# A change to a kernel

A Trainium2 kernel in Tile for eight cores. Each change is traced through the code before it is run; then its result is given, and at the end why.

## The inputs

From the reference program:

~~~python
kernel_name = 'mk_prb_d1_jaxref_r8_8176f8'
~~~

The reference program's inputs, by name, type and shape, before any split over the cores:

~~~text
L0_attn_h: bfloat16 [4, 512, 128]
L0_attn_Wq: bfloat16 [128, 1024]
L0_attn_Wk: bfloat16 [128, 1024]
L0_attn_Wv: bfloat16 [128, 1024]
L0_attn_Wo: bfloat16 [1024, 128]
L0_attn_gamma: bfloat16 [128]
L0_attn_beta: bfloat16 [128]
L0_ffn_router_w: bfloat16 [8, 128]
L0_ffn_gate_w: bfloat16 [8, 128, 256]
L0_ffn_gate_b: bfloat16 [8, 256]
L0_ffn_up_w: bfloat16 [8, 128, 256]
L0_ffn_up_b: bfloat16 [8, 256]
L0_ffn_down_w: bfloat16 [8, 256, 128]
L0_ffn_down_b: bfloat16 [8, 128]
~~~

## The kernel

This version passes the check below.

~~~python
import math
from concourse import bass, mybir
from concourse.libnrt import (
    PhysicalAddress,
    get_dma_mask_from_physical,
    logical_to_physical_core_id,
)
FP32 = mybir.dt.float32
BF16 = mybir.dt.bfloat16
U32 = mybir.dt.uint32
ACT = mybir.ActivationFunctionType
OP = mybir.AluOpType
AX = mybir.AxisListType
CORES = 8
P = 128
D = 128
NH = 8
DH = 64
TOK = 512
NE = 8
LN_EPS = 1e-5
WARM = 8
SUM_MAX = 2.0**60
SUM_MIN = 2.0**-60
MANUAL = {mybir.EngineType.PE, mybir.EngineType.DVE, mybir.EngineType.Activation}
SCALE = 1.0 / math.sqrt(DH)
def input_shard_spec():
    return {
        "L0_attn_h": (("core_a", "core_b"), None, None),
    }
def _peer(arm, rank):
    logical = arm.logical - arm.logical % CORES + rank
    phys = logical_to_physical_core_id(logical, arm.node_id_4, trn_type="TRN2")
    return PhysicalAddress.from_phys(phys), get_dma_mask_from_physical(arm.pa.phys, phys)
def kernel(tc, ins, outs):
    from contextlib import ExitStack
    nc = tc.nc
    h = ins["L0_attn_h"]
    out = outs[0]
    groups = [list(range(CORES))]
    with ExitStack() as ctx:
        cp = ctx.enter_context(tc.sbuf_pool(name="const", bufs=1))
        fp = ctx.enter_context(tc.sbuf_pool(name="fall", bufs=2))
        wp = ctx.enter_context(tc.sbuf_pool(name="work", bufs=3))
        dp = ctx.enter_context(tc.tile_pool(name="dram", bufs=1, space=bass.MemoryType.DRAM))
        big = ctx.enter_context(tc.psum_pool(name="big", bufs=3))
        sm = ctx.enter_context(tc.psum_pool(name="sm", bufs=2))
        x = cp.tile([P, 4, D], BF16, name="x")
        nc.sync.dma_start(
            out=x[:].rearrange("p (f n) d -> p f (n d)", n=2),
            in_=h[0, :, :].rearrange("(f p n) d -> p f (n d)", f=2, n=2),
        )
        wk = cp.tile([P, 512], BF16, name="wk")
        wq = cp.tile([P, 512], BF16, name="wq")
        wv = cp.tile([P, 512], BF16, name="wv")
        wo = cp.tile([P, 4, D], BF16, name="wo")
        hs = nc.sync.partition_id() % 2
        nc.sync.dma_start(out=wk[:], in_=ins["L0_attn_Wk"][:, bass.ds(hs * 512, 512)])
        nc.sync.dma_start(out=wq[:], in_=ins["L0_attn_Wq"][:, bass.ds(hs * 512, 512)])
        nc.sync.dma_start(out=wv[:], in_=ins["L0_attn_Wv"][:, bass.ds(hs * 512, 512)])
        rw = cp.tile([NE, D], BF16, name="rw")
        nc.sync.dma_start(out=rw[:], in_=ins["L0_ffn_router_w"][:, :])
        gw = cp.tile([P, NE, 256], BF16, name="gw")
        uw = cp.tile([P, NE, 256], BF16, name="uw")
        dw = cp.tile([P, NE, 2, D], BF16, name="dw")
        gb = cp.tile([P, NE, 2], BF16, name="gb")
        ub = cp.tile([P, NE, 256], BF16, name="ub")
        db = cp.tile([P, D], BF16, name="db")
        gam = cp.tile([P, D], BF16, name="gam")
        nc.sync.dma_start(out=wo[:], in_=ins["L0_attn_Wo"][bass.ds(hs * 512, 512), :].rearrange("(c p) d -> p c d", p=P))
        nc.sync.dma_start(out=gw[:], in_=ins["L0_ffn_gate_w"].rearrange("e d f -> d e f"))
        nc.sync.dma_start(out=uw[:], in_=ins["L0_ffn_up_w"].rearrange("e d f -> d e f"))
        with nc.allow_non_contiguous_dma(reason="bias columns"):
            nc.sync.dma_start(out=gb[:], in_=ins["L0_ffn_gate_b"].rearrange("e (p c) -> p e c", c=2))
        nc.sync.dma_start(out=dw[:], in_=ins["L0_ffn_down_w"].rearrange("e (p c) d -> p e c d", c=2))
        nc.sync.dma_start(out=gam[:], in_=ins["L0_attn_gamma"][:].partition_broadcast(P))
        nc.scalar.preload_act_table_set("natural_log_exp_and_others")
        ident = cp.tile([P, P], BF16, name="ident")
        nc.vector.memset(ident[:], 0.0)
        ones = cp.tile([P, TOK], BF16, name="ones")
        nc.vector.memset(ones[:], 1.0)
        eps = cp.tile([P, 1], FP32, name="eps")
        nc.vector.memset(eps[:], LN_EPS)
        mhalf = cp.tile([P, 2], FP32, name="mhalf")
        nc.vector.memset(mhalf[:], -0.5)
        identf = cp.tile([P, P], FP32, name="identf")
        halfid = cp.tile([P, P], BF16, name="halfid")
        nc.gpsimd.affine_select(
            out=ident[:], in_=ident[:], compare_op=OP.not_equal, fill=1.0, base=0,
            pattern=[[-1, P]], channel_multiplier=1,
        )
        nc.gpsimd.memset(ub[:].bitcast(FP32), 0.0)
        nc.gpsimd.memset(db[:], 0.0)
        nc.sync.dma_start(out=db[32:33, :], in_=ins["L0_attn_beta"][:].unsqueeze(0))
        nc.sync.dma_start(out=ub[0:1, :, :], in_=ins["L0_ffn_up_b"][:, :].unsqueeze(0))
        nc.sync.dma_start(out=db[0:NE, :], in_=ins["L0_ffn_down_b"][:, :])
        hp = nc.gpsimd.partition_id() % 2
        hv = nc.vector.partition_id() % 2
        vaug = cp.tile([P, 4, NH, DH + 1], BF16, name="vaug")
        iota = cp.tile([P, 2, NE], FP32, name="iota")
        recv = cp.tile([P, CORES, 2 * D], BF16, name="recv")
        prcv = cp.tile([P, 2 * D + 2], BF16, name="prcv")
        warm = big.tile([P, 2, TOK], FP32, name="big")
        for _ in range(WARM):
            nc.tensor.matmul(warm[:, 0, :], lhsT=ones[:, 0:P], rhs=ones[:], start=True, stop=True)
        st = cp.tile([P, 4, 6], FP32, name="st")
        mv = cp.tile([P, 4, 3], FP32, name="mv")
        xn = cp.tile([P, 4, D], BF16, name="xn")
        xnT = cp.tile([P, TOK], BF16, name="xnT")
        for hf in range(2):
            for t in (2 * hf, 2 * hf + 1):
                nc.vector.bn_stats(st[:, t, :], x[:, t, :])
                nc.vector.bn_aggr(mv[:, t, 0:2], st[:, t, :])
            ts = slice(2 * hf, 2 * hf + 2)
            nc.scalar.activation(mv[:, ts, 2], mv[:, ts, 1], ACT.Ln, bias=eps[:, 0:1])
            nc.scalar.activation(mv[:, ts, 2], mv[:, ts, 2], ACT.Exp, scale=-0.5)
        rwT = cp.tile([P, NE], BF16, name="rwT")
        xT = cp.tile([P, 256], BF16, name="xT")
        xo = cp.tile([P, 2, D], BF16, name="xo")
        nc.gpsimd.tensor_copy(xo[:], x[:, bass.ds(hp * 2, 2), :])
        with tc.manual_schedule(engines=MANUAL):
            for t in range(4):
                nc.vector.tensor_scalar(
                    xn[:, t, :], x[:, t, :], mv[:, t, 0:1], mv[:, t, 2:3], OP.subtract, OP.mult
                )
            for hf in range(2):
                pt = sm.tile([P, 256], BF16, name="sm")
                for k, t in enumerate((2 * hf, 2 * hf + 1)):
                    nc.tensor.transpose(pt[:, k * P : (k + 1) * P], xn[:, t, :], ident[:])
                if hf == 0:
                    nc.scalar.copy(xnT[:, hf * 256 : (hf + 1) * 256], pt[:])
                else:
                    nc.vector.tensor_copy(xnT[:, hf * 256 : (hf + 1) * 256], pt[:])
            prt = big.tile([P, 256 + NE], BF16, name="big")
            nc.tensor.transpose(prt[:, 256 : 256 + NE], rw[:], ident[0:NE, 0:NE])
            for t in range(2):
                nc.tensor.transpose(prt[:, t * P : (t + 1) * P], xo[:, t, :], ident[:])
            nc.vector.tensor_copy(rwT[:], prt[:, 256 : 256 + NE])
            nc.vector.tensor_copy(xT[:], prt[:, 0:256])
        mvo = cp.tile([P, 2, 3], FP32, name="mvo")
        xnTo = cp.tile([P, 256], BF16, name="xnTo")
        nc.gpsimd.tensor_copy(identf[:], ident[:])
        nc.gpsimd.tensor_scalar(halfid[:], ident[:], 0.5, None, OP.mult)
        nc.gpsimd.memset(vaug[:, :, :, DH : DH + 1], 1.0)
        for e in range(NE):
            nc.gpsimd.memset(iota[:, :, e], float(e))
        nc.gpsimd.tensor_copy(mvo[:], mv[:, bass.ds(hp * 2, 2), :])
        nc.gpsimd.tensor_copy(xnTo[:], xnT[:, bass.ds(hp * 256, 256)])
        nc.gpsimd.memset(recv[:].bitcast(FP32), 0.0)
        raw = cp.tile([P, 3, NE], FP32, name="raw")
        lg = cp.tile([P, 2, NE], FP32, name="lg")
        top = cp.tile([P, 2, 8], FP32, name="top")
        idx = cp.tile([P, 2, 8], U32, name="idx")
        idxf = cp.tile([P, 2, 2], FP32, name="idxf")
        ex = cp.tile([P, 2, NE], FP32, name="ex")
        zs = cp.tile([P, 2], FP32, name="zs")
        m0 = cp.tile([P, 2, NE], FP32, name="m0")
        m1 = cp.tile([P, 2, NE], FP32, name="m1")
        pe = cp.tile([P, 2, NE], FP32, name="pe")
        ss = cp.tile([P, 2], FP32, name="ss")
        peT = cp.tile([P, 256], BF16, name="peT")
        nc.gpsimd.memset(peT[:], 0.0)
        nc.gpsimd.memset(peT[32:33, :], 1.0)
        pdr = dp.tile([NE, 256], BF16, name="pdr")
        pbc = cp.tile([P, NE, 256], BF16, name="pbc")
        xnp = cp.tile([P, NE, 256], BF16, name="xnp")
        gbf = cp.tile([P, NE, 2], FP32, name="gbf")
        def bc(ap):
            return ap.unsqueeze(2).to_broadcast([P, 2, NE])
        def router_raw():
            pl = sm.tile([P, 3, NE], FP32, name="sm")
            nc.tensor.matmul(pl[:, 2, :], lhsT=ones[:, 0:P], rhs=rwT[:], start=True, stop=True)
            for t in range(2):
                nc.tensor.matmul(pl[:, t, :], lhsT=xT[:, t * P : (t + 1) * P], rhs=rwT[:], start=True, stop=True)
            nc.vector.tensor_copy(raw[:], pl[:])
        def router_top():
            nc.gpsimd.tensor_tensor(m0[:], raw[:, 2:3, :].to_broadcast([P, 2, NE]), bc(mvo[:, :, 0]), OP.mult)
            nc.gpsimd.tensor_tensor(lg[:], raw[:, 0:2, :], m0[:], OP.subtract)
            for t in range(2):
                nc.vector.max(top[:, t, :], lg[:, t, :])
            for t in range(2):
                nc.vector.max_index(idx[:, t, :], top[:, t, :], lg[:, t, :])
            nc.vector.tensor_copy(idxf[:], idx[:, :, 0:2])
            nc.vector.tensor_tensor(m0[:], iota[:], idxf[:, :, 0:1].to_broadcast([P, 2, NE]), OP.is_equal)
            nc.vector.tensor_tensor(m1[:], iota[:], idxf[:, :, 1:2].to_broadcast([P, 2, NE]), OP.is_equal)
            nc.gpsimd.tensor_tensor(lg[:], lg[:], bc(top[:, :, 0]), OP.subtract)
            nc.gpsimd.tensor_tensor(lg[:], lg[:], bc(mvo[:, :, 2]), OP.mult)
            nc.gpsimd.tensor_tensor(m0[:], m0[:], m1[:], OP.add)
        def router_exp():
            nc.scalar.activation(ex[:], lg[:], ACT.Exp)
        def router_probs():
            nc.gpsimd.tensor_tensor(pe[:], ex[:], m0[:], OP.mult)
            nc.vector.reduce_sum(zs[:], ex[:], axis=AX.X)
            nc.vector.reduce_sum(ss[:], pe[:], axis=AX.X)
            nc.vector.scalar_tensor_tensor(ss[:], zs[:], 1e-9, ss[:], OP.mult, OP.add)
            nc.vector.reciprocal(ss[:], ss[:])
            nc.gpsimd.tensor_tensor(pe[:], pe[:], bc(ss[:]), OP.mult)
        def router_spread():
            ppt = sm.tile([NE, 256], FP32, name="sm")
            for t in range(2):
                nc.tensor.transpose(ppt[:, t * P : (t + 1) * P], pe[:, t, :], identf[:])
            nc.vector.tensor_copy(peT[0:NE, :], ppt[:])
            nc.sync.dma_start(out=pdr[:], in_=peT[0:NE, :])
            for q in range(2):
                es = slice(q * 4, q * 4 + 4)
                nc.sync.dma_start(
                    out=pbc[:, es, :].rearrange("p e t -> p (e t)"),
                    in_=pdr[es, :].rearrange("e t -> (e t)").partition_broadcast(P),
                )
            nc.gpsimd.tensor_copy(gbf[:], gb[:])
            for e in range(NE):
                nc.gpsimd.tensor_tensor(xnp[:, e, :], xnTo[:], pbc[:, e, :], OP.mult)
        qT = cp.tile([P, 4, TOK], BF16, name="qT")
        kT = cp.tile([P, 4, TOK], BF16, name="kT")
        at = cp.tile([P, 4, NH * DH], BF16, name="at")
        atT = cp.tile([P, 4, TOK], BF16, name="atT")
        rinv = cp.tile([P, NH, 4], FP32, name="rinv")
        pts = [cp.tile([P, 4, 2, TOK], BF16, name=f"pt{c}") for c in range(4)]
        def qk0():
            quarter = []
            for i in range(4):
                if i < 2:
                    quarter.append(sm.tile([P, 256], FP32, name="sm")[:])
                else:
                    quarter.append(big.tile([P, 2, TOK], FP32, name="big")[:, 0, 0:256])
            for i in range(4):
                cols = slice((i % 2) * 256, (i % 2) * 256 + 256)
                w, dst = ((wq, qT), (wk, kT))[i // 2]
                nc.tensor.matmul(quarter[i], lhsT=w[:, 0:P], rhs=xnT[:, cols], start=True, stop=True)
                if i % 2 == 0:
                    nc.scalar.copy(dst[:, 0, cols], quarter[i])
                else:
                    nc.vector.tensor_copy(dst[:, 0, cols], quarter[i])
        def project(w, dst, c):
            pq = sm.tile([P, TOK], FP32, name="sm")
            nc.tensor.matmul(pq[:], lhsT=w[:, c * P : (c + 1) * P], rhs=xnT[:], start=True, stop=True)
            nc.vector.tensor_copy(dst[:, c, :], pq[:])
        def vproj(t):
            pv = sm.tile([P, TOK], FP32, name="sm")
            nc.tensor.matmul(pv[:], lhsT=xnT[:, t * P : (t + 1) * P], rhs=wv[:], start=True, stop=True)
            nc.vector.tensor_copy(vaug[:, t, :, 0:DH], pv[:].rearrange("p (n d) -> p n d", n=NH))
        def scores(c, jc):
            ps = big.tile([P, 2, TOK], FP32, name="big")
            for k in range(2):
                r = slice(k * DH, (k + 1) * DH)
                nc.tensor.matmul(
                    ps[:, k, :], lhsT=kT[r, c, jc * P : (jc + 1) * P], rhs=qT[r, c, :],
                    start=True, stop=True,
                )
            nc.scalar.activation(pts[c][:, jc, :, :], ps[:], ACT.Exp, scale=SCALE)
        def pvmul(n):
            c, k = divmod(n, 2)
            po = sm.tile([P, 4, DH + 1], FP32, name="sm")
            for it in range(4):
                for jc in range(4):
                    nc.tensor.matmul(
                        po[:, it, :], lhsT=pts[c][:, jc, k, it * P : (it + 1) * P], rhs=vaug[:, jc, n, :],
                        start=jc == 0, stop=jc == 3,
                    )
            nc.vector.reciprocal(rinv[:, n, :], po[:, :, DH])
            nc.vector.tensor_mul(
                at[:, :, n * DH : (n + 1) * DH], po[:, :, 0:DH],
                rinv[:, n, :].unsqueeze(2).to_broadcast([P, 4, DH]),
            )
        def turn(c):
            pa = sm.tile([P, TOK], BF16, name="sm")
            for it in range(4):
                nc.tensor.transpose(pa[:, it * P : (it + 1) * P], at[:, it, c * P : (c + 1) * P], ident[:])
            nc.vector.tensor_copy(atT[:, c, :], pa[:])
        hT = cp.tile([P, NE, 2, 256], BF16, name="hT")
        pgs = {}
        def gate_up(e):
            if e == NE - 1:
                pair = [big.tile([P, 2, 2, 256], FP32, name="big") for _ in range(2)]
                pg = [pair[0][:, 0, :, :], pair[1][:, 0, :, :]]
            else:
                both = big.tile([P, 2, 2, 256], FP32, name="big")
                pg = [both[:, 0, :, :], both[:, 1, :, :]]
            for c in range(2):
                nc.tensor.matmul(pg[0][:, c, :], lhsT=gw[:, e, c::2], rhs=xnTo[:], start=True, stop=True)
            for c in range(2):
                nc.tensor.matmul(pg[1][:, c, :], lhsT=uw[:, e, c::2], rhs=xnp[:, e, :], start=True, stop=False)
                nc.tensor.matmul(pg[1][:, c, :], lhsT=ub[:, e, c::2], rhs=pbc[:, e, :], start=False, stop=True)
            pgs[e] = pg
        def hidden(e):
            pg = pgs.pop(e)
            sg = wp.tile([P, 2, 256], BF16, name="sg")
            for c in range(2):
                nc.scalar.activation(sg[:, c, :], pg[0][:, c, :], ACT.Silu, bias=gbf[:, e, c : c + 1])
                if e == NE - 1:
                    nc.vector.tensor_mul(hT[:, e, c, :], pg[1][:, c, :], sg[:, c, :])
            if e < NE - 1:
                nc.vector.tensor_mul(hT[:, e, :, :], pg[1], sg[:])
        def down(e):
            for c in range(2):
                for t in range(2):
                    nc.tensor.matmul(
                        pd[:, t, :], lhsT=hT[:, e, c, t * P : (t + 1) * P], rhs=dw[:, e, c, :],
                        start=False, stop=(e == NE - 1 and t == 1 and c == 1),
                    )
        good = cp.tile([P, 2], BF16, name="good")
        ext = cp.tile([P, 2], FP32, name="ext")
        flag = cp.tile([1, 1], U32, name="flag")
        def check_sums():
            sums = rinv[:].rearrange("p n t -> p (n t)")
            nc.vector.tensor_reduce(ext[:, 0:1], sums, axis=AX.X, op=OP.max)
            nc.vector.tensor_reduce(ext[:, 1:2], sums, axis=AX.X, op=OP.min)
            nc.vector.tensor_scalar(ext[:, 0:1], ext[:, 0:1], 1.0 / SUM_MIN, None, OP.is_le)
            nc.vector.scalar_tensor_tensor(
                good[:], ext[:, 1:2].to_broadcast([P, 2]), 1.0 / SUM_MAX, ext[:, 0:1].to_broadcast([P, 2]),
                OP.is_ge, OP.mult,
            )
            pc = sm.tile([P, 2], FP32, name="sm")
            nc.tensor.matmul(pc[:], lhsT=ones[:, 0:P], rhs=good[:], start=True, stop=True)
            nc.vector.tensor_copy(psend[:, 2 * D : 2 * D + 2], pc[:])
        psend = cp.tile([P, 2 * D + 2], BF16, name="psend")
        y = cp.tile([P, 2, D], FP32, name="y")
        with tc.manual_schedule(engines=MANUAL | {mybir.EngineType.Pool}):
            qk0()
            project(wk, kT, 1)
            project(wq, qT, 1)
            scores(0, 0)
            scores(0, 1)
            router_raw()
            vproj(0)
            scores(0, 2)
            scores(0, 3)
            vproj(1)
            router_top()
            vproj(2)
            vproj(3)
            scores(1, 0)
            router_exp()
            scores(1, 1)
            project(wk, kT, 2)
            project(wq, qT, 2)
            router_probs()
            scores(1, 2)
            scores(1, 3)
            pvmul(0)
            pvmul(1)
            scores(2, 0)
            scores(2, 1)
            router_spread()
            project(wk, kT, 3)
            project(wq, qT, 3)
            scores(2, 2)
            scores(2, 3)
            turn(0)
            pvmul(2)
            pvmul(3)
            scores(3, 0)
            scores(3, 1)
            turn(1)
            pvmul(4)
            pvmul(5)
            scores(3, 2)
            scores(3, 3)
            turn(2)
            gate_up(0)
            gate_up(1)
            pvmul(6)
            pvmul(7)
            gate_up(2)
            turn(3)
            check_sums()
            pw = sm.tile([P, 4, D], FP32, name="sm")
            nc.tensor.matmul(
                pw[:].rearrange("p n d -> p (n d)"), lhsT=halfid[:], rhs=xn[:].rearrange("p n d -> p (n d)"),
                start=True, stop=False,
            )
            for c in range(4):
                for it in range(4):
                    nc.tensor.matmul(
                        pw[:, it, :], lhsT=atT[:, c, it * P : (it + 1) * P], rhs=wo[:, c, :],
                        start=False, stop=(c == 3 and it == 3),
                    )
            hidden(0)
            hidden(1)
            nc.vector.tensor_copy(
                psend[:, 0 : 2 * D].rearrange("p (n d) -> p n d", n=2), pw[:, bass.ds(2 - hv * 2, 2), :]
            )
        res = cp.tile([P, 2, D], BF16, name="res")
        st2 = cp.tile([P, 2, 6], FP32, name="st2")
        mv2 = cp.tile([P, 2, 2], FP32, name="mv2")
        rs2 = cp.tile([P, 2], FP32, name="rs2")
        def norm_stats():
            nc.vector.tensor_add(
                y[:], pw[:, bass.ds(hv * 2, 2), :], prcv[:, 0 : 2 * D].rearrange("p (n d) -> p n d", n=2)
            )
            nc.vector.tensor_tensor(flag[:], psend[0:1, 2 * D : 2 * D + 1], prcv[0:1, 2 * D : 2 * D + 1], OP.add)
            row_stats()
        def row_stats():
            for t in range(2):
                nc.vector.bn_stats(st2[:, t, :], y[:, t, :])
            for t in range(2):
                nc.vector.bn_aggr(mv2[:, t, :], st2[:, t, :])
            nc.gpsimd.tensor_scalar(rs2[:], mv2[:, :, 1], LN_EPS, None, OP.add)
            nc.gpsimd.tensor_tensor(rs2[:], rs2[:], mhalf[:], OP.pow)
        def norm_apply():
            for t in range(2):
                nc.gpsimd.tensor_scalar(
                    y[:, t, :], y[:, t, :], mv2[:, t, 0:1], rs2[:, t : t + 1], OP.subtract, OP.mult
                )
            nc.gpsimd.tensor_tensor(y[:], y[:], gam[:].unsqueeze(1).to_broadcast([P, 2, D]), OP.mult)
        def attention_with_max():
            nc.gpsimd.tensor_copy(y[:], xn[:, bass.ds(hp * 2, 2), :])
            with tc.For_i(0, 8 * P, P, hint_engines=()) as c:
                cs = bass.ds(c, P)
                fw = fp.tile([P, 4, P], BF16, name="fw")
                for i, w in enumerate(("L0_attn_Wk", "L0_attn_Wq", "L0_attn_Wv")):
                    nc.sync.dma_start(out=fw[:, i, :], in_=ins[w][:, cs])
                nc.sync.dma_start(out=fw[:, 3, :], in_=ins["L0_attn_Wo"][cs, :])
                fk = fp.tile([P, TOK], BF16, name="fk")
                fq = fp.tile([P, 256], BF16, name="fq")
                fv = fp.tile([P, 4, P], BF16, name="fv")
                fa = fp.tile([P, 2, P], BF16, name="fa")
                pk = big.tile([P, 2, TOK], FP32, name="big")
                nc.tensor.matmul(pk[:, 0, :], lhsT=fw[:, 0, :], rhs=xnT[:], start=True, stop=True)
                nc.vector.tensor_copy(fk[:], pk[:, 0, :])
                nc.tensor.matmul(pk[:, 1, 0:256], lhsT=fw[:, 1, :], rhs=xnTo[:], start=True, stop=True)
                nc.vector.tensor_copy(fq[:], pk[:, 1, 0:256])
                pv = big.tile([P, 4, P], FP32, name="big")
                for t in range(4):
                    nc.tensor.matmul(
                        pv[:, t, :], lhsT=xnT[:, t * P : (t + 1) * P], rhs=fw[:, 2, :], start=True, stop=True
                    )
                nc.vector.tensor_copy(fv[:], pv[:])
                for k in range(2):
                    r = slice(k * DH, (k + 1) * DH)
                    for t in range(2):
                        ps = big.tile([P, TOK], FP32, name="big")
                        nc.tensor.matmul(
                            ps[:], lhsT=fq[r, t * P : (t + 1) * P], rhs=fk[r, :], start=True, stop=True
                        )
                        fm = fp.tile([P, 3], FP32, name="fm")
                        nc.vector.tensor_reduce(fm[:, 0:1], ps[:], axis=AX.X, op=OP.max)
                        nc.vector.tensor_scalar(fm[:, 1:2], fm[:, 0:1], -SCALE, None, OP.mult)
                        fe = fp.tile([P, TOK], BF16, name="fe")
                        nc.scalar.activation(
                            fe[:], ps[:], ACT.Exp, bias=fm[:, 1:2], scale=SCALE, accum_out=fm[:, 2:3]
                        )
                        nc.vector.reciprocal(fm[:, 2:3], fm[:, 2:3])
                        pt = big.tile([P, 4, P], BF16, name="big")
                        for j in range(4):
                            nc.tensor.transpose(pt[:, j, :], fe[:, j * P : (j + 1) * P], ident[:])
                        ft = fp.tile([P, 4, P], BF16, name="ft")
                        nc.vector.tensor_copy(ft[:], pt[:])
                        po = big.tile([P, DH], FP32, name="big")
                        for j in range(4):
                            nc.tensor.matmul(po[:], lhsT=ft[:, j, :], rhs=fv[:, j, r], start=j == 0, stop=j == 3)
                        nc.vector.tensor_scalar(fa[:, t, r], po[:], fm[:, 2:3], None, OP.mult)
                for t in range(2):
                    pt = big.tile([P, P], BF16, name="big")
                    nc.tensor.transpose(pt[:], fa[:, t, :], ident[:])
                    ft = fp.tile([P, P], BF16, name="ft")
                    nc.vector.tensor_copy(ft[:], pt[:])
                    po = big.tile([P, D], FP32, name="big")
                    nc.tensor.matmul(po[:], lhsT=ft[:], rhs=fw[:, 3, :], start=True, stop=True)
                    nc.vector.tensor_add(y[:, t, :], y[:, t, :], po[:])
            row_stats()
            norm_apply()
        with tc.collective(replica_groups=groups, shared_outs=[prcv[:], recv[:]], sems=3) as cc:
            s_pair, s_near, s_far = cc.sems
            for arm in tc.SwitchCoreId([mybir.EngineType.Pool], n=512):
                rank = arm.logical % CORES
                pa_, mask = _peer(arm, rank ^ 1)
                cc.remote_dma(
                    prcv[:], psend[:], remote_sem=s_pair, pid=pa_.pnc, routing_id=pa_.rid, dma_engine_mask=mask
                )
            cc.wait_inc(s_pair, 16, acquire=[prcv[:]])
            pd = sm.tile([P, 2, D], FP32, name="sm")
            with tc.manual_schedule(engines=MANUAL):
                for t in range(2):
                    nc.tensor.matmul(pd[:, t, :], lhsT=ident[:], rhs=xo[:, t, :], start=t == 0, stop=False)
                    nc.tensor.matmul(pd[:, t, :], lhsT=peT[:, t * P : (t + 1) * P], rhs=db[:], start=False, stop=False)
                gate_up(3)
                down(0)
                hidden(2)
                gate_up(4)
                down(1)
                norm_stats()
                for e in range(3, NE):
                    hidden(e)
                    if e + 2 < NE:
                        gate_up(e + 2)
                    down(e - 1)
                    if e == 3:
                        norm_apply()
                    if e == 5:
                        safe = nc.values_load(flag[0:1, 0:1], min_val=0, max_val=2 * P)
            with tc.If(safe < 2 * P, preferred_fallthrough_block=False):
                attention_with_max()
            with tc.manual_schedule(engines=MANUAL):
                down(NE - 1)
                nc.vector.tensor_add(res[:], y[:], pd[:])
            for arm in tc.SwitchCoreId([mybir.EngineType.Pool], n=512):
                rank = arm.logical % CORES
                if rank == 0:
                    cc.wait_inc(s_near, 16 * 3, acquire=[recv[:, 1:4, :]])
                    cc.wait_inc(s_far, 8 * 4, acquire=[recv[:, 4:8, :]])
                else:
                    pa_, mask = _peer(arm, 0)
                    cc.remote_dma(
                        recv[:, rank, :], res[:].rearrange("p n d -> p (n d)"), remote_sem=s_near if rank < 4 else s_far,
                        pid=pa_.pnc, routing_id=pa_.rid, dma_engine_mask=mask,
                    )
        rows = out[:, :, :].flatten_outer_dims().rearrange("(r p n) d -> p r (n d)", p=P, n=2)
        nc.scalar.dma_start(out=rows[:, 0, :], in_=res[:].rearrange("p n d -> p (n d)"))
        nc.sync.dma_start(out=rows[:, 1:4, :], in_=recv[:, 1:4, :])
        nc.scalar.dma_start(out=rows[:, 4:8, :], in_=recv[:, 4:8, :])
~~~

## The check

Each version is built for the chip and then run in the instruction-level simulator with its race detector on. The run must end, and the outputs must be finite and agree with the reference within bounds. A version can fail by a data race, a semaphore race, a deadlock, NaN or inf, wrong values, a read of memory that it has not written, or a refusal by the build. The simulator fills memory that was never written with NaN and refuses most reads of bytes that still belong to an earlier tile. Tile gives a tile its slot at its first write; tiles of one tag take their slots in the order in which the code first writes them, while other ready work may be reordered; a deadlock over slots is found when the kernel is built. The race detector takes semaphore waits and drains, with what follows from them, as order. Queue order serves between TensorE's matmuls and transposes, except in the row-tile case below; on another engine it does not order a compute instruction's write after an earlier compute instruction's read, whatever the distance. It also counts as data races, when nothing orders them, two engines on one PSUM bank and 32-partition quadrant, reads included; two matmuls from different row tiles of one tiling mode into one bank and quadrant; and two Pool instructions in which different Q7 cores both read or both write the same 16 partitions, the cores being counted from each operand's start partition. A wait on an engine's compute instruction covers its earlier compute instructions. Most reads of SBUF or PSUM bytes last written under another tensor's name are refused, padding included.

## Change 1, to the kernel above

~~~diff
--- before.py
+++ after.py
@@ -84,7 +84,6 @@
         mhalf = cp.tile([P, 2], FP32, name="mhalf")
         nc.vector.memset(mhalf[:], -0.5)
         identf = cp.tile([P, P], FP32, name="identf")
-        halfid = cp.tile([P, P], BF16, name="halfid")
         nc.gpsimd.affine_select(
             out=ident[:], in_=ident[:], compare_op=OP.not_equal, fill=1.0, base=0,
             pattern=[[-1, P]], channel_multiplier=1,
@@ -140,7 +139,6 @@
         mvo = cp.tile([P, 2, 3], FP32, name="mvo")
         xnTo = cp.tile([P, 256], BF16, name="xnTo")
         nc.gpsimd.tensor_copy(identf[:], ident[:])
-        nc.gpsimd.tensor_scalar(halfid[:], ident[:], 0.5, None, OP.mult)
         nc.gpsimd.memset(vaug[:, :, :, DH : DH + 1], 1.0)
         for e in range(NE):
             nc.gpsimd.memset(iota[:, :, e], float(e))
@@ -310,6 +308,7 @@
                 good[:], ext[:, 1:2].to_broadcast([P, 2]), 1.0 / SUM_MAX, ext[:, 0:1].to_broadcast([P, 2]),
                 OP.is_ge, OP.mult,
             )
+        def count_sums():
             pc = sm.tile([P, 2], FP32, name="sm")
             nc.tensor.matmul(pc[:], lhsT=ones[:, 0:P], rhs=good[:], start=True, stop=True)
             nc.vector.tensor_copy(psend[:, 2 * D : 2 * D + 2], pc[:])
@@ -348,37 +347,35 @@
             scores(2, 3)
             turn(0)
             pvmul(2)
-            pvmul(3)
             scores(3, 0)
             scores(3, 1)
-            turn(1)
+            pvmul(3)
             pvmul(4)
-            pvmul(5)
             scores(3, 2)
             scores(3, 3)
+            turn(1)
+            pvmul(5)
             turn(2)
             gate_up(0)
             gate_up(1)
             pvmul(6)
             pvmul(7)
             gate_up(2)
+            check_sums()
             turn(3)
-            check_sums()
+            count_sums()
             pw = sm.tile([P, 4, D], FP32, name="sm")
-            nc.tensor.matmul(
-                pw[:].rearrange("p n d -> p (n d)"), lhsT=halfid[:], rhs=xn[:].rearrange("p n d -> p (n d)"),
-                start=True, stop=False,
-            )
             for c in range(4):
                 for it in range(4):
                     nc.tensor.matmul(
                         pw[:, it, :], lhsT=atT[:, c, it * P : (it + 1) * P], rhs=wo[:, c, :],
-                        start=False, stop=(c == 3 and it == 3),
+                        start=(c == 0 and it == 0), stop=(c == 3 and it == 3),
                     )
             hidden(0)
             hidden(1)
-            nc.vector.tensor_copy(
-                psend[:, 0 : 2 * D].rearrange("p (n d) -> p n d", n=2), pw[:, bass.ds(2 - hv * 2, 2), :]
+            nc.vector.tensor_add(
+                psend[:, 0 : 2 * D].rearrange("p (n d) -> p n d", n=2),
+                pw[:, bass.ds(2 - hv * 2, 2), :], xn[:, bass.ds(2 - hv * 2, 2), :],
             )
         res = cp.tile([P, 2, D], BF16, name="res")
         st2 = cp.tile([P, 2, 6], FP32, name="st2")
@@ -399,7 +396,7 @@
             nc.gpsimd.tensor_tensor(rs2[:], rs2[:], mhalf[:], OP.pow)
         def norm_apply():
             for t in range(2):
-                nc.gpsimd.tensor_scalar(
+                nc.vector.tensor_scalar(
                     y[:, t, :], y[:, t, :], mv2[:, t, 0:1], rs2[:, t : t + 1], OP.subtract, OP.mult
                 )
             nc.gpsimd.tensor_tensor(y[:], y[:], gam[:].unsqueeze(1).to_broadcast([P, 2, D]), OP.mult)
@@ -415,49 +412,46 @@
                 fq = fp.tile([P, 256], BF16, name="fq")
                 fv = fp.tile([P, 4, P], BF16, name="fv")
                 fa = fp.tile([P, 2, P], BF16, name="fa")
-                pk = big.tile([P, 2, TOK], FP32, name="big")
-                nc.tensor.matmul(pk[:, 0, :], lhsT=fw[:, 0, :], rhs=xnT[:], start=True, stop=True)
-                nc.vector.tensor_copy(fk[:], pk[:, 0, :])
-                nc.tensor.matmul(pk[:, 1, 0:256], lhsT=fw[:, 1, :], rhs=xnTo[:], start=True, stop=True)
-                nc.vector.tensor_copy(fq[:], pk[:, 1, 0:256])
-                pv = big.tile([P, 4, P], FP32, name="big")
+                bank = sm.tile([P, TOK], FP32, name="sm")
+                pk, pq, ps, po = bank[:], bank[:, 0:256], bank[:], bank[:, 0:P]
+                pv = bank[:].rearrange("p (t d) -> p t d", t=4)
+                pt = bank[:].bitcast(BF16)[:, 0:TOK].rearrange("p (t d) -> p t d", t=4)
+                nc.tensor.matmul(pk, lhsT=fw[:, 0, :], rhs=xnT[:], start=True, stop=True)
+                nc.vector.tensor_copy(fk[:], pk)
+                nc.tensor.matmul(pq, lhsT=fw[:, 1, :], rhs=xnTo[:], start=True, stop=True)
+                nc.vector.tensor_copy(fq[:], pq)
                 for t in range(4):
                     nc.tensor.matmul(
                         pv[:, t, :], lhsT=xnT[:, t * P : (t + 1) * P], rhs=fw[:, 2, :], start=True, stop=True
                     )
-                nc.vector.tensor_copy(fv[:], pv[:])
+                nc.vector.tensor_copy(fv[:], pv)
                 for k in range(2):
                     r = slice(k * DH, (k + 1) * DH)
                     for t in range(2):
-                        ps = big.tile([P, TOK], FP32, name="big")
                         nc.tensor.matmul(
-                            ps[:], lhsT=fq[r, t * P : (t + 1) * P], rhs=fk[r, :], start=True, stop=True
+                            ps, lhsT=fq[r, t * P : (t + 1) * P], rhs=fk[r, :], start=True, stop=True
                         )
                         fm = fp.tile([P, 3], FP32, name="fm")
-                        nc.vector.tensor_reduce(fm[:, 0:1], ps[:], axis=AX.X, op=OP.max)
+                        nc.vector.tensor_reduce(fm[:, 0:1], ps, axis=AX.X, op=OP.max)
                         nc.vector.tensor_scalar(fm[:, 1:2], fm[:, 0:1], -SCALE, None, OP.mult)
                         fe = fp.tile([P, TOK], BF16, name="fe")
                         nc.scalar.activation(
-                            fe[:], ps[:], ACT.Exp, bias=fm[:, 1:2], scale=SCALE, accum_out=fm[:, 2:3]
+                            fe[:], ps, ACT.Exp, bias=fm[:, 1:2], scale=SCALE, accum_out=fm[:, 2:3]
                         )
                         nc.vector.reciprocal(fm[:, 2:3], fm[:, 2:3])
-                        pt = big.tile([P, 4, P], BF16, name="big")
                         for j in range(4):
                             nc.tensor.transpose(pt[:, j, :], fe[:, j * P : (j + 1) * P], ident[:])
                         ft = fp.tile([P, 4, P], BF16, name="ft")
-                        nc.vector.tensor_copy(ft[:], pt[:])
-                        po = big.tile([P, DH], FP32, name="big")
+                        nc.vector.tensor_copy(ft[:], pt)
                         for j in range(4):
-                            nc.tensor.matmul(po[:], lhsT=ft[:, j, :], rhs=fv[:, j, r], start=j == 0, stop=j == 3)
-                        nc.vector.tensor_scalar(fa[:, t, r], po[:], fm[:, 2:3], None, OP.mult)
+                            nc.tensor.matmul(po[:, 0:DH], lhsT=ft[:, j, :], rhs=fv[:, j, r], start=j == 0, stop=j == 3)
+                        nc.vector.tensor_scalar(fa[:, t, r], po[:, 0:DH], fm[:, 2:3], None, OP.mult)
                 for t in range(2):
-                    pt = big.tile([P, P], BF16, name="big")
-                    nc.tensor.transpose(pt[:], fa[:, t, :], ident[:])
+                    nc.tensor.transpose(pt[:, 0, :], fa[:, t, :], ident[:])
                     ft = fp.tile([P, P], BF16, name="ft")
-                    nc.vector.tensor_copy(ft[:], pt[:])
-                    po = big.tile([P, D], FP32, name="big")
-                    nc.tensor.matmul(po[:], lhsT=ft[:], rhs=fw[:, 3, :], start=True, stop=True)
-                    nc.vector.tensor_add(y[:, t, :], y[:, t, :], po[:])
+                    nc.vector.tensor_copy(ft[:], pt[:, 0, :])
+                    nc.tensor.matmul(po, lhsT=ft[:], rhs=fw[:, 3, :], start=True, stop=True)
+                    nc.vector.tensor_add(y[:, t, :], y[:, t, :], po)
             row_stats()
             norm_apply()
         with tc.collective(replica_groups=groups, shared_outs=[prcv[:], recv[:]], sems=3) as cc:
@@ -480,19 +474,25 @@
                 gate_up(4)
                 down(1)
                 norm_stats()
-                for e in range(3, NE):
-                    hidden(e)
-                    if e + 2 < NE:
-                        gate_up(e + 2)
-                    down(e - 1)
-                    if e == 3:
-                        norm_apply()
-                    if e == 5:
-                        safe = nc.values_load(flag[0:1, 0:1], min_val=0, max_val=2 * P)
+                hidden(3)
+                gate_up(5)
+                down(2)
+                hidden(4)
+                norm_apply()
+                gate_up(6)
+                down(3)
+                safe = nc.values_load(flag[0:1, 0:1], min_val=0, max_val=2 * P)
+                hidden(5)
+                gate_up(7)
+                down(4)
             with tc.If(safe < 2 * P, preferred_fallthrough_block=False):
                 attention_with_max()
             with tc.manual_schedule(engines=MANUAL):
-                down(NE - 1)
+                hidden(6)
+                down(5)
+                hidden(7)
+                down(6)
+                down(7)
                 nc.vector.tensor_add(res[:], y[:], pd[:])
             for arm in tc.SwitchCoreId([mybir.EngineType.Pool], n=512):
                 rank = arm.logical % CORES
~~~

### Trace

1. Hunks in order.
- `halfid` and its Pool write go.
- `check_sums` splits; a new `count_sums` holds `pc` (tag sm), the matmul and the copy into `psend`.
- The order of `pvmul(3)`, `turn(1)`, `pvmul(5)` and `check_sums` moves.
- `pw` loses the `halfid` matmul; `start` is now at c=0, it=0.
- `psend` becomes `tensor_add` of `pw` and `xn`.
- `norm_apply`'s subtract and multiply move to VectorE.
- The fallback uses one sm tile `bank` in place of the big tiles, with a BF16 view.
- The expert loop is unrolled; `values_load` comes earlier; `hidden(6)`, `down(5)`, `hidden(7)`, `down(6)` fall after the If.

2. `halfid` removal. Its only reader was the removed matmul, so no name dangles. Is the residual still counted once? Before, each core of a pair put 0.5·xn into all four blocks, and `y` summed two halves. Now the sender adds `xn[:, ds(2 - hv*2, 2), :]` to the partner's rows, and the receiver adds its own `pw` without xn. With hv=0 the sender ships blocks 2,3 and the receiver with hv=1 reads `pw` blocks 2,3. One xn arrives. Both cores of a pair had to hold the same tokens for the old sum also: it added attention halves row by row. The sum agrees apart from bf16 rounding.

3. `pw` flags. Tile [P,4,128] fp32 is 2048 bytes, one bank. The matmul at c=0, it=0 has start and clears the bits of the whole bank across all quadrants. At it=1, start=False meets clear bits on columns 128–255 and overwrites; it=2,3 likewise. At c=1, it=0 the bits are set, so it adds. At c=3, it=3 it adds the last term. The Trainium skill's PSUM page names this idiom: start only on the first matmul in a bank, disjoint columns. Did another group open in this bank between? The `pc` group sits in the other sm slot and ends earlier. All 512 columns are written before the read.

4. The new `tensor_add`: one PSUM input (`pw`, fp32), one SBUF input (`xn`, bf16), output SBUF bf16, shapes [P,2,128] throughout. The offset is 0 or 2, inside four blocks. VectorE permits one PSUM tensor input. `xn` is written by four VectorE instructions much earlier under the same name, and nothing writes it after.

5. Order of attention work. `turn(1)` reads `at` columns 128–255, made by `pvmul(2)` and `pvmul(3)`; both come before it. `turn(2)` needs `pvmul(4)` and `pvmul(5)`; both precede. `turn(0)` still follows pvmul 0,1. `pvmul(4)` reads `pts[2]`, filled by `scores(2, 0..3)` beforehand. `pvmul(3)` reads `pts[1]`, complete. `check_sums` reads all of `rinv` after `pvmul(7)`. `count_sums` reads `good`, written by VectorE before it. `psend` is bound before the call.

6. Slots of sm, bufs=2, at the tail: `turn(3)` pa in A, pc in B, pw in A, pd in B. Each predecessor is read on VectorE earlier in the manual order, so no cycle. For the moved pvmul calls each po is drained by its own `tensor_mul` before the second next sm tile is needed.

7. Slots of big, bufs=3: g0 A, g1 B, g2 C; g3 A after hidden(0); g4 B after hidden(1); g5 C after hidden(2); g6 A after hidden(3); g7 needs two: B after hidden(4), C after hidden(5). In the new order `hidden(5)` stands before `gate_up(7)`, so PE waits only on earlier ACT and DVE work. On reaching the If, A, B and C are all live (6, 7, 7). Does the fallback take a big tile? No: every big allocation there is gone.

8. Does the fallback find an sm slot? pd is live in B, with an open accumulation. pw in A has its last read in `norm_stats`, before the If. `bank` takes A, one tile per trip. The start flags inside clear bits in A's bank only; pd's sums in B survive, and `down(5)` goes on adding.

9. One bank reused within a trip, by hand. Matmul to pk, VectorE copies to fk; pq overwrites after that read; VectorE copies fq; four pv matmuls with start=True in disjoint 128-column parts, none accumulating; the copy to fv. Then k=0, t=0: ps matmul overwrites all 512 columns, VectorE reduces, ACT exponentiates with bias `fm[:, 1:2]`. Could ACT and VectorE read the bank together? ACT needs the VectorE result derived from the reduce, and the next VectorE op, `reciprocal`, touches SBUF. Transposes need `fe`, so they follow ACT. The `ft` copy follows the transposes; the po matmuls need `ft`; the scaling into `fa` reads po; the next ps must wait for that read.

10. Row tiles: for k=0 ps uses partitions 0–63, for k=1 partitions 64–127, now always the same bank. Are two such matmuls ordered beyond queue order? Between them lie the ps read, `fe`, the transposes, `ft`, po and the VectorE read of po, and the k=1 matmul waits for that read. A semaphore chain joins them. At the last t, the transpose into `pt[:, 0, :]`, copy, matmul to po and add into y form the same kind of chain; the next transpose waits for the add.

11. The BF16 view: 512 fp32 become 1024 bf16; columns 0:512 make [P,4,128], bytes 0–1023. Each transpose writes 128 unit-stride slots from an aligned start, so every pair is an aligned word. Output dtype equals the input's. Reads stay under one tensor's name, and only written bytes are read: 64 or 128 columns of po, 512 or 128 slots of pt.

12. `norm_apply` on VectorE: `mv2` and `rs2` are both fp32 pointer scalars, y in SBUF, in place. Does the write into y race the earlier `bn_stats` reads on the same queue? The write needs `rs2`, made on Pool from `mv2`, made by `bn_aggr` from `st2`, so those reads are behind a wait. Pool's gamma multiply follows by dependence. VectorE stands waiting for Pool, and Pool has passed the `s_pair` wait since `norm_stats` ran; Pool needs nothing from later VectorE work, so there is no cycle.

13. `values_load` after `down(3)`: `flag` is written in `norm_stats`, earlier. The maximum stays 256. PE waits only on VectorE work that lies before it.

14. Work after the If: `pgs` still holds 6 and 7. down(4) is before, then down(5), down(6), down(7), each after its `hidden`. All eight experts are added, and stop is met at e=7. `hidden` uses Silu after a branch that uses Exp. The Trainium skill's activation-table page says loads are placed per block, so the block after the If gets its own load. The loop's back edge resets semaphores while gate_up results await readers beyond the If; the old code also carried dependences over it (`hT` into `down(NE - 1)`). How Tile bridges these is not printed.

15. Weighing: no fault was found. The riskiest new access is `bank` beside the open group in `pd` and the three live big tiles. It is closed by pw's last read in `norm_stats` and by the removal of every big tile from `attention_with_max`. Remaining doubt lies in the BF16 view of a PSUM tile and in work carried across the If. The forecast is a pass.

Verdict before the run: it passes the check (chance of passing: 80 in 100).

### Result

The version passed the check.

## Why change 1 passed

A near version deadlocked:

~~~text
concourse.bass_interp.DeadlockException: Deadlock detected!
Tile sm_1284 (needed by I-1266, BassTileConditionalBlock from kernel.py::492) is waiting for a slot of tag 'sm' (without tag= or offset=, a tile's tag is its name) of pool 'sm' (bufs=2); only 1 of that tag's slots is held (by sm_1161), but this control-flow block can't start until as many are free as its body uses.
If the tiles on a line above must be live at the same time, raise bufs= for their tag or give some of them another tag.
Core 0, ins I-1426, InstTensorTensor from kernel.py::500 deadlocked waiting for instruction I-1402, InstTensorTensor from kernel.py::402 to complete in instruction I-1426
[cut]
~~~

From that version to this one:

~~~diff
--- before.py
+++ after.py
@@ -413,48 +413,44 @@
                 fv = fp.tile([P, 4, P], BF16, name="fv")
                 fa = fp.tile([P, 2, P], BF16, name="fa")
-                pk = sm.tile([P, TOK], FP32, name="sm")
-                nc.tensor.matmul(pk[:], lhsT=fw[:, 0, :], rhs=xnT[:], start=True, stop=True)
-                nc.vector.tensor_copy(fk[:], pk[:])
-                pq = sm.tile([P, 256], FP32, name="sm")
-                nc.tensor.matmul(pq[:], lhsT=fw[:, 1, :], rhs=xnTo[:], start=True, stop=True)
-                nc.vector.tensor_copy(fq[:], pq[:])
-                pv = sm.tile([P, 4, P], FP32, name="sm")
+                bank = sm.tile([P, TOK], FP32, name="sm")
+                pk, pq, ps, po = bank[:], bank[:, 0:256], bank[:], bank[:, 0:P]
+                pv = bank[:].rearrange("p (t d) -> p t d", t=4)
+                pt = bank[:].bitcast(BF16)[:, 0:TOK].rearrange("p (t d) -> p t d", t=4)
+                nc.tensor.matmul(pk, lhsT=fw[:, 0, :], rhs=xnT[:], start=True, stop=True)
+                nc.vector.tensor_copy(fk[:], pk)
+                nc.tensor.matmul(pq, lhsT=fw[:, 1, :], rhs=xnTo[:], start=True, stop=True)
+                nc.vector.tensor_copy(fq[:], pq)
                 for t in range(4):
                     nc.tensor.matmul(
                         pv[:, t, :], lhsT=xnT[:, t * P : (t + 1) * P], rhs=fw[:, 2, :], start=True, stop=True
                     )
-                nc.vector.tensor_copy(fv[:], pv[:])
+                nc.vector.tensor_copy(fv[:], pv)
                 for k in range(2):
                     r = slice(k * DH, (k + 1) * DH)
                     for t in range(2):
-                        ps = sm.tile([P, TOK], FP32, name="sm")
                         nc.tensor.matmul(
-                            ps[:], lhsT=fq[r, t * P : (t + 1) * P], rhs=fk[r, :], start=True, stop=True
+                            ps, lhsT=fq[r, t * P : (t + 1) * P], rhs=fk[r, :], start=True, stop=True
                         )
                         fm = fp.tile([P, 3], FP32, name="fm")
-                        nc.vector.tensor_reduce(fm[:, 0:1], ps[:], axis=AX.X, op=OP.max)
+                        nc.vector.tensor_reduce(fm[:, 0:1], ps, axis=AX.X, op=OP.max)
                         nc.vector.tensor_scalar(fm[:, 1:2], fm[:, 0:1], -SCALE, None, OP.mult)
                         fe = fp.tile([P, TOK], BF16, name="fe")
                         nc.scalar.activation(
-                            fe[:], ps[:], ACT.Exp, bias=fm[:, 1:2], scale=SCALE, accum_out=fm[:, 2:3]
+                            fe[:], ps, ACT.Exp, bias=fm[:, 1:2], scale=SCALE, accum_out=fm[:, 2:3]
                         )
                         nc.vector.reciprocal(fm[:, 2:3], fm[:, 2:3])
-                        pt = sm.tile([P, 4, P], BF16, name="sm")
                         for j in range(4):
                             nc.tensor.transpose(pt[:, j, :], fe[:, j * P : (j + 1) * P], ident[:])
                         ft = fp.tile([P, 4, P], BF16, name="ft")
-                        nc.vector.tensor_copy(ft[:], pt[:])
-                        po = sm.tile([P, DH], FP32, name="sm")
+                        nc.vector.tensor_copy(ft[:], pt)
                         for j in range(4):
-                            nc.tensor.matmul(po[:], lhsT=ft[:, j, :], rhs=fv[:, j, r], start=j == 0, stop=j == 3)
-                        nc.vector.tensor_scalar(fa[:, t, r], po[:], fm[:, 2:3], None, OP.mult)
+                            nc.tensor.matmul(po[:, 0:DH], lhsT=ft[:, j, :], rhs=fv[:, j, r], start=j == 0, stop=j == 3)
+                        nc.vector.tensor_scalar(fa[:, t, r], po[:, 0:DH], fm[:, 2:3], None, OP.mult)
                 for t in range(2):
-                    pt = sm.tile([P, P], BF16, name="sm")
-                    nc.tensor.transpose(pt[:], fa[:, t, :], ident[:])
+                    nc.tensor.transpose(pt[:, 0, :], fa[:, t, :], ident[:])
                     ft = fp.tile([P, P], BF16, name="ft")
-                    nc.vector.tensor_copy(ft[:], pt[:])
-                    po = sm.tile([P, D], FP32, name="sm")
-                    nc.tensor.matmul(po[:], lhsT=ft[:], rhs=fw[:, 3, :], start=True, stop=True)
-                    nc.vector.tensor_add(y[:, t, :], y[:, t, :], po[:])
+                    nc.vector.tensor_copy(ft[:], pt[:, 0, :])
+                    nc.tensor.matmul(po, lhsT=ft[:], rhs=fw[:, 3, :], start=True, stop=True)
+                    nc.vector.tensor_add(y[:, t, :], y[:, t, :], po)
             row_stats()
             norm_apply()
~~~

The place most likely to break is PSUM slots at `with tc.If(safe < 2 * P, ...)`. Pool `sm` has two slots. `pd` holds one across the block: the residual and expert sums are open in it, and `down(5)`, `down(6)`, `down(7)` and the add into `res` come afterwards. In the order of the code all three `big` slots are held too, by `pgs[6]` and the pair of `pgs[7]`, and the fallback takes none of them.

The deciding rule comes from the message: where a tag's held tiles are not used in the body, a control-flow block cannot start until as many slots of that tag are free as its body uses. The near version first wrote `pk`, `pq`, `pv`, `ps`, `pt` and `po` as separate `sm` tiles, so its body used both slots. The message shows one held, by sm_1161. By the code this is `pd`, the only `sm` tile still used after the block. That tile is freed only by work after the block, so the block never starts. I-1426, likely the add into `res`, waits for I-1402, likely the gamma multiply inside the block.

`bank = sm.tile([P, TOK], FP32, name="sm")` is the only PSUM tile in this body, so one slot is enough, and `norm_stats` has made the last read of `pw` in that slot. Reuse of the bank is serial: each matmul or transpose group follows the read of the previous result. Its start flags clear bits only in that bank, so the sums in `pd` stay.

The trace in hindsight. The forecast was right. Steps 7 and 8 decided it: no `big` tile in the fallback, `pd` in one `sm` slot, and one `bank` per trip in the slot that `pw` left. The trace did not state the admission rule for a block, but its count of one tile against one free slot meets it. Step 12 is false where it says "Pool has passed the `s_pair` wait": `cc.wait_inc` executes nothing by default and holds no engine, and it is the reads of `prcv` in `norm_stats` that wait. Its finding of no cycle stands. Step 14 left open how Tile bridges the If and step 15 kept a doubt about the BF16 view; the pass shows that the build accepts both and that work carried over the If came out right in the simulator. Whether the simulated run entered the fallback, and so used the BF16 view, is not printed. A run on a chip was not run.

To carry over. When work is moved across a control-flow block so that PSUM tiles stay live over it, count for each tag the slots held at its entry and the slots its body uses. The sum must fit `bufs`, even if the body's tiles are short-lived, where the held tiles are not used in the body and, like `pd` here, are freed only by work that waits for the block.
